# A change to a kernel

A Trainium2 kernel in raw Bass for eight cores. Each change is traced through the code before it is run; then its result is given, and at the end why.

## The inputs

From the reference program:

~~~python
kernel_name = 'mk_prb_d1_jaxref_1024_94cc3e'
def setup_inputs(seed: int = 0):
    np.random.seed(seed)
    _w = jnp.asarray
    def _L0_attn_setup():
        import jax, jax.numpy as jnp
        import numpy as np
        D_MODEL = 1024
        OMEGA_DIM = 64
        VQ_CODES = 256
        VQ_DIM = 64
        N_PARAMS = OMEGA_DIM * (OMEGA_DIM - 1) // 2
        TRIU_R, TRIU_C = np.triu_indices(OMEGA_DIM, k=1)
        RMS_EPS = 1e-06
        NORM_EPS = 1e-12
        def _normalize(v):
            n = jnp.linalg.norm(v, axis=-1, keepdims=True)
            return v / jnp.maximum(n, NORM_EPS)
        def _rmsnorm(x, w):
            ms = jnp.mean(x * x, axis=-1, keepdims=True)
            return x * jax.lax.rsqrt(ms + RMS_EPS) * w
        key = jax.random.key(seed)
        ks = jax.random.split(key, 12)
        B, L = (16, 4096)
        s = 0.02
        return {'x': jax.random.normal(ks[0], (B, L, D_MODEL), jnp.float32), 'omega_proj_w': jax.random.normal(ks[1], (N_PARAMS, D_MODEL), jnp.float32) * s, 'omega_proj_b': jnp.zeros((N_PARAMS,), jnp.float32), 'omega_out_w': jax.random.normal(ks[2], (D_MODEL, OMEGA_DIM), jnp.float32) * s, 'omega_out_b': jnp.zeros((D_MODEL,), jnp.float32), 'vq_proj_in_w': jax.random.normal(ks[3], (VQ_DIM, D_MODEL), jnp.float32) * s, 'vq_proj_in_b': jnp.zeros((VQ_DIM,), jnp.float32), 'vq_proj_out_w': jax.random.normal(ks[4], (D_MODEL, VQ_DIM), jnp.float32) * s, 'vq_proj_out_b': jnp.zeros((D_MODEL,), jnp.float32), 'codebook': jax.random.normal(ks[5], (VQ_CODES, VQ_DIM), jnp.float32), 'omega_mix': jnp.float32(0.1), 'vq_mix': jnp.float32(0.05), 'norm_w': jnp.ones((D_MODEL,), jnp.float32)}
    _L0_attn_in = _L0_attn_setup()
    def _L0_ffn_setup():
        import jax, jax.numpy as jnp
        import numpy as np
        def _binarize(w):
            alpha = jax.lax.stop_gradient(jnp.mean(jnp.abs(w), axis=1, keepdims=True))
            bw = alpha * jnp.sign(w)
            return w + jax.lax.stop_gradient(bw - w)
        key = jax.random.key(seed)
        k1, k2, k3, k4, k5 = jax.random.split(key, 5)
        D, H = (1024, 4096)
        x = jax.random.normal(k1, (64, 196, D), dtype=jnp.float32)
        w1 = jax.random.normal(k2, (H, D), dtype=jnp.float32) * 0.02
        b1 = jax.random.normal(k3, (H,), dtype=jnp.float32) * 0.02
        w2 = jax.random.normal(k4, (D, H), dtype=jnp.float32) * 0.02
        b2 = jax.random.normal(k5, (D,), dtype=jnp.float32) * 0.02
        return {'x': x, 'w1': w1, 'b1': b1, 'w2': w2, 'b2': b2}
    _L0_ffn_in = _L0_ffn_setup()
    _d = {
        "L0_attn_x": _L0_attn_in["x"],
        "L0_attn_omega_proj_w": _L0_attn_in["omega_proj_w"],
        "L0_attn_omega_proj_b": _L0_attn_in["omega_proj_b"],
        "L0_attn_omega_out_w": _L0_attn_in["omega_out_w"],
        "L0_attn_omega_out_b": _L0_attn_in["omega_out_b"],
        "L0_attn_vq_proj_in_w": _L0_attn_in["vq_proj_in_w"],
        "L0_attn_vq_proj_in_b": _L0_attn_in["vq_proj_in_b"],
        "L0_attn_vq_proj_out_w": _L0_attn_in["vq_proj_out_w"],
        "L0_attn_vq_proj_out_b": _L0_attn_in["vq_proj_out_b"],
        "L0_attn_codebook": _L0_attn_in["codebook"],
        "L0_attn_omega_mix": _L0_attn_in["omega_mix"],
        "L0_attn_vq_mix": _L0_attn_in["vq_mix"],
        "L0_attn_norm_w": _L0_attn_in["norm_w"],
        "L0_ffn_w1": _L0_ffn_in["w1"],
        "L0_ffn_b1": _L0_ffn_in["b1"],
        "L0_ffn_w2": _L0_ffn_in["w2"],
        "L0_ffn_b2": _L0_ffn_in["b2"],
    }
    _x0 = _d["L0_attn_x"]
    _d["L0_attn_x"] = jax.random.normal(jax.random.fold_in(jax.random.key(seed), 1), (16, 4096, 1024), dtype=_x0.dtype)
    del _x0
    return _d
~~~

## The kernel

This version passes the check below. Parts that the changes do not touch are left out, as marked.

~~~python
import dataclasses
import numpy as np
import concourse.bass as bass
import concourse.mybir as mybir
from concourse.bass_utils import run_bass_kernel_spmd
from contextlib import ExitStack
F32 = mybir.dt.float32
BF16 = mybir.dt.bfloat16
FP8 = mybir.dt.float8e4
ALU = mybir.AluOpType
AF = mybir.ActivationFunctionType
AX = mybir.AxisListType
B, L, D, H = 16, 4096, 1024, 4096
NCORE = 8
NB = B // NCORE
TCORE = NB * L
NGRP = TCORE // 128
NTILE = TCORE // 512
OD, VQN, VQD = 64, 256, 64
LN_EPS = 1e-5
RMS_EPS = 1e-6
NDEF = 4
LAG = 14
NOP = 35
PREP_O = {1: (8, 16), 2: (28, 32), 3: (32, 40), 4: (43, 51), 5: (54, 62)}
PREP_H = {2: (16, 28), 4: (40, 43), 5: (51, 54), 6: (62, 64)}
MEAN_AT = {2: 5, 6: 1}
TTR_O = {(2, 6): (0, 3), (2, 7): (3, 6), (3, 0): (30, 33),
         (6, 2): (0, 3), (6, 3): (3, 6), (6, 4): (6, 9), (6, 5): (9, 12), (6, 6): (12, 15), (6, 7): (15, 18)}
TTR_H = {3: (6, 30), 7: (18, 33)}
CHAIN_AT = {3: 1, 7: 0}
ALPHA_AT = {0: 0, 4: 1, 8: 2, 12: 3, 16: 4, 19: 5, 22: 6, 25: 7}
XN_AT = {0: 0, 5: 1, 14: 2, 21: 3}
SQ_AT = {8: 0, 15: 1, 22: 2, 29: 3}
LIE_AT = {3: 0, 10: 1, 17: 2, 24: 3}
def bc(ap, parts, free):
    return dataclasses.replace(ap, ap=[[0, parts]] + list(free))
def ramp_h1():
    order = []
    for i in range(32 + LAG):
        if i < 32:
            order.append((0, i))
        if i >= LAG:
            order.append((1, i - LAG))
    return order
RAMP = ramp_h1()
def z_order():
    order = []
    for t in range(NDEF, NTILE):
        order += [(t, j) for j in range(4)]
        if 9 <= t < 9 + NDEF:
            order += [(t - 9, j) for j in range(4)]
    return order
ZN = {tj: n for n, tj in enumerate(z_order())}
def rc(g):
    return 8 * (g // 4) + g % 4
def nmc(g):
    return rc(g) + 4
def h1_seq(t, m):
    if t < 2:
        return RAMP.index((t, m))
    return 32 * t + m
def signs_by(i):
    if i < LAG:
        return i + 5
    return min(64, LAG + 5 + (7 * (i - LAG)) // 5)
def o2_bank(o):
    if o < 6:
        return (3, 4, 5, 6, 7, 2)[o]
    return 3 + o % 2
def build_program():
    nc = bass.Bass("TRN2", target_bir_lowering=False)
    def din(name, shape):
        return nc.dram_tensor(name, shape, F32, kind="ExternalInput").ap()
    x_h = din("x", [TCORE, D])
    out_h = nc.dram_tensor("out", [TCORE, D], F32, kind="ExternalOutput").ap()
    w1_h = din("w1t", [32, 128, D])
    w2_h = din("w2t", [32, 128, D])
    b1_h = din("b1c", [128, 32])
    b2_h = din("b2", [1, D])
    gam_h = din("gam", [1, D])
    opw_h = din("opwz", [32, 96, D])
    opb_h = din("opbz", [96, 32])
    vqw_h = din("vqw", [VQD, D])
    vqb_h = din("vqb", [VQD, 1])
    stack_h = din("owstack", [128, D])
    rows_h = din("obrows", [2, D])
    cbT_h = din("cbT", [VQD, VQN])
    cbz_h = din("cbz", [128, 2 * 128])
    mix_h = din("mix", [1, 2])
    eye_h = din("eyef", [128, 128])
    rev_h = din("rev", [1, VQN])
    ctx = ExitStack()
    def sb(name, shape, dtp):
        return ctx.enter_context(nc.sbuf_tensor(name, shape, dtp))
    s1T = sb("s1T", [128, 32 * D], FP8)
    s2T = sb("s2T", [128, 32 * D], FP8)
    g0 = sb("g0", [128, 32 * 512], BF16)
    g1 = sb("g1", [128, 32 * 512], BF16)
    xn_a = sb("xn_a", [128, 8 * 512], BF16)
    am_reg = sb("am_reg", [128, 8 * 512], BF16)
    xbr = sb("xbr", [128, 2 * D], F32)
    xnb = sb("xnb", [128, 2 * D], BF16)
    pring = sb("pring", [128, 3 * D], F32)
    wreg = sb("wreg", [128, 6 * D], F32)
    acc = sb("acc", [128, D], F32)
    xh = sb("xh", [65, 5 * 512], BF16)
    stt = sb("stt", [128, 2 * NGRP], F32)
    eyef = sb("eyef_s", [128, 128], F32)
    ones128 = sb("ones128", [128, 128], F32)
    alpha1 = sb("alpha1", [128, 32], F32)
    b1c = sb("b1c_s", [128, 32], F32)
    konst = sb("konst", [128, 4], F32)
    st6 = sb("st6", [128, 2 * 12], F32)
    mv = sb("mv", [128, 4 * 2], F32)
    ve = sb("ve", [128, 4], F32)
    ms = sb("ms", [128, 4], F32)
    ve2 = sb("ve2", [128, 4], F32)
    rstd2 = sb("rstd2", [128, 4], F32)
    nmrs = sb("nmrs", [128, 1], F32)
    mixr = sb("mixr", [128, 2], F32)
    cbz = sb("cbz_s", [128, 2 * 128], F32)
    cbT = sb("cbT_s", [64, VQN], F32)
    cbn = sb("cbn", [128, 2], F32)
    opb_s = sb("opb_s", [96, 32], F32)
    P = sb("P", [96, 32], F32)
    vqb_s = sb("vqb_s", [64, 1], F32)
    vqc = sb("vqc", [64, 1], F32)
    vqs = sb("vqs", [1, 1], F32)
    vqn = sb("vqn", [1, 1], F32)
    mx = sb("mx", [1, 1], F32)
    sc_c = sb("sc_c", [128, 2], F32)
    ohc = sb("ohc", [128, 2], F32)
    km1 = sb("km1", [128, 65], F32)
    km2 = sb("km2", [2, 65], F32)
    U = sb("U", [64, 64], F32)
    omg = sb("omg", [64, 64], F32)
    om2 = sb("om2", [64, 64], F32)
    gt = sb("gt", [64, 64], F32)
    def over(base, name, shape, dtp, off):
        return nc.alloc_sbuf_tensor_at(name, shape, dtp, offset=nc.lookup_mloc(base).addr + off)
    zbuf = over(g1, "zbuf", [128, 4 * D], F32, 0)
    preb = over(g1, "preb", [128, 2 * D], F32, 16384)
    tmp = over(g1, "tmp", [128, 2 * 512], F32, 24576)
    junk = over(g1, "junk", [128, D], BF16, 28672)
    rowS = over(g1, "rowS", [1, VQN], F32, 30720)
    rev = over(g1, "rev_s", [1, VQN], F32, 31744)
    xnb_x = over(g1, "xnb_x", [128, 2 * D], BF16, 24576)
    xn_b = over(am_reg, "xn_b", [128, 8 * 512], BF16, 0)
    alpha2 = over(am_reg, "alpha2", [128, D], F32, 0)
    Mb = [over(am_reg, f"Mb{b}", [65, D], BF16, 4096 + 2048 * b) for b in range(2)]
    gamma_rep = over(wreg, "gamma_rep", [128, D], F32, 8192)
    b2_rep = over(wreg, "b2_rep", [128, D], F32, 12288)
    wab = over(wreg, "wab", [128, 8 * 128], F32, 12288)
    KB = [ctx.enter_context(nc.psum_tensor(f"K{i}", [128, 512], F32)) for i in range(8)]
    def sem(name):
        return ctx.enter_context(nc.semaphore(name))
    ld_p = [sem(f"ld_p{i}") for i in range(3)]
    ld_w = [sem(f"ld_w{i}") for i in range(4)]
    ld_q = [sem(f"ld_q{i}") for i in range(5)]
    ld_xb = [sem(f"ld_xb{i}") for i in range(2)]
    ld_tr = [sem(f"ld_tr{i}") for i in range(4)]
    ld_z = [sem(f"ld_z{i}") for i in range(4)]
    ld_d = [sem(f"ld_d{i}") for i in range(3)]
    ld_op = [sem(f"ld_op{i}") for i in range(4)]
    ld_eye = sem("ld_eye"); ld_b1 = sem("ld_b1"); ld_gb = sem("ld_gb"); ld_small = sem("ld_small")
    ld_late = sem("ld_late")
    st = [sem(f"st{j}") for j in range(4)]
    st_d = [sem(f"st_d{i}") for i in range(3)]
    pe_h1 = sem("pe_h1"); pe_o2 = sem("pe_o2"); pe_al = sem("pe_al"); pe_a2 = sem("pe_a2")
    pe_lie = sem("pe_lie"); pe_g1 = sem("pe_g1"); pe_ch = sem("pe_ch"); pe_fin = sem("pe_fin")
    act_sgn = sem("act_sgn"); act_gelu = sem("act_gelu"); act_xh = sem("act_xh")
    act_xn = sem("act_xn"); act_sq = sem("act_sq"); act_xnb = sem("act_xnb")
    dve_init = sem("dve_init"); dve_red = sem("dve_red"); dve_al = sem("dve_al"); dve_mv = sem("dve_mv")
    dve_nmr = sem("dve_nmr"); dve_acc = sem("dve_acc"); dve_ev = sem("dve_ev")
    dve_y = sem("dve_y"); dve_pre = sem("dve_pre"); dve_z = sem("dve_z"); dve_hs = sem("dve_hs")
    dve_hm = sem("dve_hm"); dve_ttr = sem("dve_ttr"); dve_par = sem("dve_par"); dve_ch = sem("dve_ch")
    dve_mb = sem("dve_mb"); dve_cbn = sem("dve_cbn")
    pool_rs = sem("pool_rs"); pool_r2 = sem("pool_r2"); pool_cbn = sem("pool_cbn"); pool_vq = sem("pool_vq")
    def xn_of(t):
        return xn_b if t == 1 else xn_a
    def g_of(t):
        return g1 if t == 1 else g0
    def xh_of(t):
        s = t if t < NDEF else NDEF
        return xh[:, 512 * s: 512 * (s + 1)]
    def ystage(t, j):
        if t < 2:
            return wslot(j)
        return zbuf[:, D * j: D * (j + 1)]
    def xslot(t, j):
        if t < NDEF:
            e = (4 * t + j) % 3
            return pring[:, D * e: D * (e + 1)]
        return zbuf[:, D * j: D * (j + 1)]
    def wslot(i):
        r = (0, 1, 4, 5)[i % 4]
        return wreg[:, D * r: D * (r + 1)]
    def op_ring(e):
        return wslot(e)
    def pslot(g):
        if g == 3:
            return preb[:, 0:D]
        if 4 <= g < 8:
            return zbuf[:, D * (g - 4): D * (g - 3)]
        return pring[:, D * (g % 3): D * (g % 3 + 1)]
    def rowbuf(t, j):
        if t < 2 and j >= 2:
            return xnb_x[:, D * (j - 2): D * (j - 1)]
        return xnb[:, D * (j % 2): D * (j % 2 + 1)]
    def p_landed(g):
        if 3 <= g < 8:
            return ld_q[g - 3], 16
        return ld_p[g % 3], 16 if g < 3 else 16 * ((g - 8) // 3 + 2)
    def sync_prog(sy):
        def prep_load(g):
            if 8 <= g < 11:
                sy.wait_ge(dve_acc, 8)
            elif g >= 11:
                sy.wait_ge(dve_acc, g - 2)
            sy.dma_start(out=pslot(g), in_=x_h[128 * g: 128 * (g + 1), :]).then_inc(p_landed(g)[0], 16)
        issued = {"x": 8}
        def prep_upto(last):
            for g in range(issued["x"], min(last + 1, NGRP)):
                prep_load(g)
            issued["x"] = max(issued["x"], last + 1)
        def xb_load(t, j):
            if 4 * t + j >= 10:
                sy.wait_ge(act_xnb, 4 * t + j - 1)
            sy.dma_start(out=xbr[:, D * (j % 2): D * (j % 2 + 1)],
                         in_=x_h[512 * t + 128 * j: 512 * t + 128 * (j + 1), :]).then_inc(ld_xb[j % 2], 16)
        def w_load(i):
            if i >= 4:
                sy.wait_ge(act_sgn, i - 3)
                sy.wait_ge(dve_red, i - 3)
            src = w1_h[i, :, :] if i < 32 else w2_h[i - 32, :, :]
            sy.dma_start(out=wslot(i), in_=src).then_inc(ld_w[i % 4], 16)
        def z_load(t, j):
            sy.wait_ge(st[j], 16 * t)
            sy.dma_start(out=zbuf[:, D * j: D * (j + 1)],
                         in_=x_h[512 * t + 128 * j: 512 * t + 128 * (j + 1), :]).then_inc(ld_z[j], 16)
        def turn(t, j):
            sy.wait_ge(act_xnb, 4 * t + j + 1)
            if t >= 2:
                sy.wait_ge(pe_h1, 32 * t)
            sy.dma_start_transpose(out=xn_of(t)[:].rearrange("p (c q) -> p c q", c=8)[:, :, 128 * j: 128 * (j + 1)],
                                   in_=rowbuf(t, j)).then_inc(ld_tr[j], 16)
        def def_load(d, j):
            e = 4 * d + j
            if e >= 3:
                sy.wait_ge(st_d[e % 3], 16 * (e // 3))
            else:
                sy.wait_ge(dve_acc, NGRP)
            sy.dma_start(out=xslot(d, j),
                         in_=x_h[512 * d + 128 * j: 512 * d + 128 * (j + 1), :]).then_inc(ld_d[e % 3], 16)
        def op_load(b, i):
            e = NOP * b + i
            if e < 4:
                sy.wait_ge(st[e], 32)
            elif (e - 4) % NOP < 33:
                sy.wait_ge(dve_ttr, 33 * ((e - 4) // NOP) + (e - 4) % NOP + 1)
            else:
                sy.wait_ge(pe_fin, (e - 4) // NOP + 1)
            slot = op_ring(e)
            if i < 32:
                sy.dma_start(out=slot[0:96, :], in_=opw_h[i, :, :]).then_inc(ld_op[e % 4], 16)
            elif i == 32:
                sy.dma_start(out=slot[0:64, :], in_=vqw_h[:, :]).then_inc(ld_op[e % 4], 16)
            elif i == 33:
                sy.dma_start(out=slot, in_=stack_h[:, :]).then_inc(ld_op[e % 4], 16)
            else:
                sy.dma_start(out=slot[0:2, :], in_=rows_h[:, :]).then_inc(ld_op[e % 4], 16)
        for g in range(4):
            prep_load(g)
        for i in range(4):
            w_load(i)
        for j in range(4):
            turn(0, j)
        for g in range(4, 8):
            prep_load(g)
        for i in range(4, 64):
            w_load(i)
            if 17 <= i < 21:
                turn(1, i - 17)
            if i == 50:
                prep_upto(10)
        xb_load(2, 0)
        xb_load(2, 1)
        for t in range(1, NTILE):
            if 2 <= t < NTILE - 1:
                xb_load(t + 1, 0)
                xb_load(t + 1, 1)
            if t >= NDEF:
                z_load(t, 2)
            if t in PREP_H:
                for g in range(*PREP_H[t]):
                    prep_upto(g + 3 if t == 2 else g + 2)
            if t >= NDEF:
                z_load(t, 3)
            if t == 2:
                sy.wait_ge(pe_o2, 16)
                sy.dma_start(out=rev[:, :], in_=rev_h[:, :]).then_inc(ld_late, 16)
                sy.dma_start(out=cbT[:, :], in_=cbT_h[:, :]).then_inc(ld_late, 16)
            if t in (2, 6):
                for i in range(4):
                    op_load(t // 4, i)
            if t in TTR_H:
                for i in range(TTR_H[t][0] + 4, min(TTR_H[t][1] + 4, NOP)):
                    op_load(t // 4, i)
            if 9 <= t < 9 + NDEF:
                for j in range(3):
                    def_load(t - 9, j)
            if t >= 2 and t < NTILE - 1:
                turn(t + 1, 0)
                xb_load(t + 1, 2)
                turn(t + 1, 1)
                xb_load(t + 1, 3)
            for u in range(8):
                if t in PREP_O and u < PREP_O[t][1] - PREP_O[t][0]:
                    prep_upto(PREP_O[t][0] + u + (3 if t == 1 else 2))
                if t >= 2 and t < NTILE - 1 and u == 0:
                    turn(t + 1, 2)
                    turn(t + 1, 3)
                if t == 1 and u == 5:
                    turn(2, 0)
                    xb_load(2, 2)
                if t == 1 and u == 6:
                    turn(2, 1)
                    xb_load(2, 3)
                if (t, u) in TTR_O:
                    for i in range(*TTR_O[(t, u)]):
# ... lines 332 to 337 left out
            if t == 1:
                turn(2, 2)
                turn(2, 3)
    def gpsimd_prog(g):
        def rs(gg):
            c = gg % 4
            g.wait_ge(dve_mv, gg + 1)
            g.tensor_tensor(ve[:, c: c + 1], mv[:, 2 * c + 1: 2 * c + 2], konst[:, 0:1], ALU.add)
            g.drain()
            g.tensor_tensor(stt[:, rc(gg): rc(gg) + 1], ve[:, c: c + 1], konst[:, 1:2], ALU.pow).then_inc(pool_rs, 1)
        def r2(n):
            c = n % 4
            g.wait_ge(act_sq, n + 1)
            g.tensor_tensor(ve2[:, c: c + 1], ms[:, c: c + 1], konst[:, 2:3], ALU.add)
            g.drain()
            g.tensor_tensor(rstd2[:, c: c + 1], ve2[:, c: c + 1], konst[:, 1:2], ALU.pow).then_inc(pool_r2, 1)
        def store(t, j):
            if t < NDEF:
                g.wait_ge(dve_ev, 8 * t + 2 * j + 2)
            else:
                g.wait_ge(dve_y, 8 * (t - NDEF) + 2 * j + 2)
            g.dma_start(out=out_h[512 * t + 128 * j: 512 * t + 128 * (j + 1), :],
                        in_=ystage(t, j)).then_inc(st[j], 16)
        def store_def(d, j):
            e = 4 * d + j
            g.wait_ge(dve_z, ZN[(d, j)] + 1)
            g.wait_ge(st[j], 16 * (d + 1))
            g.dma_start(out=out_h[512 * d + 128 * j: 512 * d + 128 * (j + 1), :],
                        in_=xslot(d, j), accum_op=ALU.add).then_inc(st_d[e % 3], 16)
# ... lines 367 to 426 left out
    def bc_cols(tl, col, n):
        a = tl[:, col: col + 1]
        return dataclasses.replace(a, ap=[list(a.ap[0]), [0, n]])
    def tensor_prog(t_):
# ... lines 431 to 446 left out
        def o2_unit(t, u):
# ... lines 448 to 450 left out
            if o < 8:
                t_.wait_ge(dve_ev, o - 5)
            else:
                t_.wait_ge(dve_ev, o - 1)
            bank = KB[o2_bank(o)]
            for k in range(32):
                if u == 0:
                    t_.wait_ge(act_gelu, h1_seq(t, k) + 1)
                mm = t_.matmul(bank[:, :], gsrc[:, 512 * k + 128 * j: 512 * k + 128 * (j + 1)],
                               s2T[:, D * k + 512 * hf: D * k + 512 * (hf + 1)],
                               start=(k == 0), stop=(k == 31))
            mm.then_inc(pe_o2, 1)
        def lie(t, j):
            n = ZN[(t, j)]
            if n >= 1:
                t_.wait_ge(dve_pre, n)
            if t == 7 and j == 0:
                t_.wait_ge(dve_hm, 2)
            t_.wait_ge(act_xh, t + 1)
            t_.wait_ge(dve_mb, t // 8 + 1)
            w = xh_of(t)[0:65, 128 * j: 128 * (j + 1)]
            M = Mb[t // 8]
            t_.matmul(KB[5][:, :], w, M[0:65, 0:512], start=True, stop=True)
            t_.matmul(KB[6][:, :], w, M[0:65, 512:1024], start=True, stop=True).then_inc(pe_lie, 1)
        def mean_rows(b):
            t_.wait_ge(dve_hs, b + 1)
            if b == 1:
                t_.wait_ge(dve_pre, ZN[(6, 3)] + 1)
            t_.matmul(KB[5][:, :], ones128[:, :], acc[:, 0:512], start=True, stop=True)
            t_.matmul(KB[6][:, :], ones128[:, :], acc[:, 512:1024], start=True, stop=True).then_inc(pe_g1, 1)
        def chain(b, step):
            mb = KB[7]
# ... lines 483 to 524 left out
        t_.wait_ge(dve_init, 2)
        for i in range(32 + LAG):
            if i < 32:
                h1(0, i)
            if i in ALPHA_AT:
                q = ALPHA_AT[i]
                t_.wait_ge(dve_red, 4 * q + 4)
                if q >= 2:
                    t_.wait_ge(dve_al, q - 1)
                t_.matmul(KB[6 + q % 2][:, :], ones128[:, :], wab[:, 512 * (q % 2): 512 * (q % 2 + 1)],
                          start=True, stop=True).then_inc(pe_al, 1)
            if i >= LAG:
                h1(1, i - LAG)
        t_.wait_ge(dve_al, 8)
        for k in range(32):
            t_.wait_ge(act_sgn, 33 + k)
            for o in range(5):
                j, hf = o // 2, o % 2
                mm = t_.matmul(KB[o2_bank(o)][:, :], g0[:, 512 * k + 128 * j: 512 * k + 128 * (j + 1)],
                               s2T[:, D * k + 512 * hf: D * k + 512 * (hf + 1)],
                               start=(k == 0), stop=(k == 31))
                if k == 31:
                    mm.then_inc(pe_o2, 1)
        t_.wait_ge(act_gelu, 64)
        for k in range(32):
# ... lines 550 to 553 left out
            mm = t_.matmul(KB[2][:, :], g0[:, 512 * k + 256: 512 * k + 384],
                           s2T[:, D * k + 512: D * k + 1024], start=(k == 0), stop=(k == 31))
        mm.then_inc(pe_o2, 1)
        o2_unit(0, 6)
# ... lines 558 to 575 left out
    def vector_prog(v):
        done = {"acc": 0}
        def stats(g):
            x = pslot(g)
            s = st6[:, 12 * (g % 2): 12 * (g % 2 + 1)]
            c = g % 4
            v.wait_ge(*p_landed(g))
            v.bn_stats(s[:, 0:6], x[:, 0:512])
            v.bn_stats(s[:, 6:12], x[:, 512:1024])
            v.drain()
            if g >= 4:
                v.wait_ge(pool_rs, g - 3)
            v.bn_aggr(mv[:, 2 * c: 2 * c + 2], s).then_inc(dve_mv, 1)
        def shift(g):
            c = g % 4
            v.wait_ge(pool_rs, g + 1)
            v.scalar_tensor_tensor(stt[:, nmc(g): nmc(g) + 1], mv[:, 2 * c: 2 * c + 1], -1.0,
                                   stt[:, rc(g): rc(g) + 1], ALU.mult, ALU.mult).then_inc(dve_nmr, 1)
        def accum(g):
            if g % 32 == 0:
                v.tensor_scalar(acc[:], pslot(g), stt[:, rc(g): rc(g) + 1], None, ALU.mult).then_inc(dve_acc, 1)
            else:
                v.scalar_tensor_tensor(acc[:], pslot(g), stt[:, rc(g): rc(g) + 1], acc[:],
                                       ALU.mult, ALU.add).then_inc(dve_acc, 1)
            v.drain()
        def accum_to(last):
            for g in range(done["acc"], last + 1):
                shift(g)
                accum(g)
            done["acc"] = last + 1
        def prep(g):
            stats(g)
            accum_to(g - 1)
        def red(i):
            q = i // 4
            v.wait_ge(ld_w[i % 4], 16 * (i // 4 + 1))
            if q >= 2:
                v.wait_ge(pe_al, q - 1)
            v.tensor_reduce(wab[:, 128 * (i % 8): 128 * (i % 8 + 1)],
                            wslot(i).rearrange("p (h c) -> p h c", c=8),
                            axis=AX.X, op=ALU.add, apply_absolute_value=True).then_inc(dve_red, 1)
        def diag(q):
            v.wait_ge(pe_al, q + 1)
            if q == 0:
                v.wait_ge(ld_eye, 16)
            for r in range(4):
                i = 4 * q + r
                dd = v.scalar_tensor_tensor(wab[:, 128 * (i % 8): 128 * (i % 8 + 1)],
                                            KB[6 + q % 2][:, 128 * r: 128 * (r + 1)], 1.0 / D, eyef[:, :],
                                            ALU.mult, ALU.mult, accum_out=alpha1[:, i: i + 1])
            dd.then_inc(dve_al, 1)
        def w2abs(kp):
            i = 32 + 2 * kp
            v.wait_ge(ld_w[i % 4], 16 * (i // 4 + 1))
            v.wait_ge(ld_w[i % 4 + 1], 16 * (i // 4 + 1))
            if kp == 0:
                lo, n, dst = 0, 2, 3
            elif kp % 2 == 0:
                lo, n, dst = 0, 3, 3
            else:
                lo, n, dst = 3, 3, 2
            v.tensor_reduce(wreg[:, D * dst: D * (dst + 1)],
                            wreg[:, D * lo: D * (lo + n)].rearrange("p (r d) -> p d r", r=n),
                            axis=AX.X, op=ALU.add, apply_absolute_value=True).then_inc(dve_red, 2)
            v.drain()
        def ev(o):
            t, u = o // 8, o % 8
# ... lines 643 to 645 left out
            if t < NDEF:
                if t in (1, 3) and hf == 0:
                    v.wait_ge(st[j], 16 * t)
                dst = ystage(t, j)[:, s]
            else:
                dst = tmp[:, 512 * (o % 2): 512 * (o % 2 + 1)]
            v.scalar_tensor_tensor(dst, KB[o2_bank(o)][:, :], 1.0, alpha2[:, s],
                                   ALU.mult, ALU.mult).then_inc(dve_ev, 1)
        def add_z(o):
            t, u = o // 8, o % 8
            j, hf = u // 2, u % 2
            if t >= NDEF:
                zz = zbuf[:, D * j + 512 * hf: D * j + 512 * hf + 512]
                v.tensor_tensor(zz, zz, tmp[:, 512 * (o % 2): 512 * (o % 2 + 1)], ALU.add).then_inc(dve_y, 1)
        def pre(n):
            v.wait_ge(act_xn, n + 1)
            v.wait_ge(pe_lie, n + 1)
            b = D * (n % 2)
            v.tensor_tensor(preb[:, b: b + 512], preb[:, b: b + 512], KB[5][:, :], ALU.add)
            v.tensor_tensor(preb[:, b + 512: b + D], preb[:, b + 512: b + D], KB[6][:, :],
                            ALU.add).then_inc(dve_pre, 1)
        def fin(t, j):
            n = ZN[(t, j)]
            pb = preb[:, D * (n % 2): D * (n % 2 + 1)]
            xs = xslot(t, j)
            v.wait_ge(pool_r2, n + 1)
            if n == 0:
                v.wait_ge(ld_gb, 32)
            v.scalar_tensor_tensor(pb, pb, rstd2[:, n % 4: n % 4 + 1], gamma_rep[:], ALU.mult, ALU.mult)
            v.drain()
            v.tensor_tensor(xs, xs, pb, ALU.add)
            v.drain()
            v.tensor_tensor(xs, xs, b2_rep[:], ALU.add).then_inc(dve_z, 1)
        def hsum(b):
            v.tensor_reduce(nmrs[:, :], stt[:, 64 * b: 64 * (b + 1)].rearrange(
                "p (t a j) -> p t a j", a=2, j=4)[:, :, 1, :], axis=AX.XY, op=ALU.add)
            v.drain()
            v.tensor_scalar(acc[:], acc[:], nmrs[:, 0:1], None, ALU.add).then_inc(dve_hs, 1)
        def hm(b):
            v.wait_ge(pe_g1, b + 1)
            v.tensor_scalar(acc[:, 0:512], KB[5][:, :], 1.0 / L, None, ALU.mult)
            v.tensor_scalar(acc[:, 512:1024], KB[6][:, :], 1.0 / L, None, ALU.mult).then_inc(dve_hm, 1)
            v.drain()
        def ttr(b, i):
            e = NOP * b + i
            r = op_ring(e)
            v.wait_ge(ld_op[e % 4], 16 * (e // 4 + 1))
            n = 96 if i < 32 else 64
            dst = P[:, i: i + 1] if i < 32 else vqc[:, 0:1]
            v.scalar_tensor_tensor(r[0:n, :], r[0:n, :], 1.0, acc[0:n, :], ALU.mult, ALU.mult,
                                   accum_out=dst).then_inc(dve_ttr, 1)
        def params(b):
            v.drain()
            if b == 0:
                v.wait_ge(ld_small, 96)
            v.tensor_tensor(P[:, :], P[:, :], opb_s[:, :], ALU.add)
            v.tensor_tensor(vqc[:, :], vqc[:, :], vqb_s[:, :], ALU.add).then_inc(dve_par, 1)
        def cb_norm():
            v.wait_ge(ld_small, 96)
            for u in range(2):
                cc = v.scalar_tensor_tensor(tmp[:, 0:64], cbz[:, 128 * u + 64: 128 * u + 128], 1.0,
                                            cbz[:, 128 * u + 64: 128 * u + 128],
                                            ALU.mult, ALU.mult, accum_out=cbn[:, u: u + 1])
                v.drain()
            cc.then_inc(dve_cbn, 1)
        def cb_norm_inv():
            v.wait_ge(pool_cbn, 1)
            v.tensor_scalar_max(cbn[:, :], cbn[:, :], 1e-12)
            v.drain()
            v.reciprocal(cbn[:, :], cbn[:, :])
            v.drain()
        def chain(b, step):
            mb = KB[7]
# ... lines 719 to 725 left out
            if step == 1:
                v.wait_ge(pool_vq, b + 1)
                v.tensor_scalar_max(vqn[:, :], vqs[:, :], 1e-12)
                v.tensor_tensor(omg[:, :], U[:, :], mb[0:64, 128:192], ALU.subtract)
                v.drain()
                v.reciprocal(vqn[:, :], vqn[:, :])
                v.tensor_tensor(gt[:, :], eyef[0:64, 0:64], omg[:, :], ALU.subtract)
                v.drain()
                v.tensor_scalar(rowS[:, :], mb[0:1, 256:512], vqn[:, 0:1], None, ALU.mult)
                v.drain()
                v.reduce_max(mx[:, :], rowS[:, :], axis=AX.X)
                v.drain()
                v.scalar_tensor_tensor(rowS[:, :], rowS[:, :], mx[:, 0:1], rev[:, :], ALU.is_ge, ALU.mult)
                v.drain()
                v.reduce_max(mx[:, :], rowS[:, :], axis=AX.X)
                v.drain()
                v.tensor_scalar(rowS[:, :], rev[:, :], mx[:, 0:1], None, ALU.is_equal).then_inc(dve_ch, 1)
            if step == 2:
                v.tensor_copy(om2[:, :], mb[0:64, 192:256])
                v.scalar_tensor_tensor(gt[:, :], mb[0:64, 192:256], -0.5, gt[:, :], ALU.mult, ALU.add)
                v.tensor_copy(ohc[:, :], mb[:, 68:70]).then_inc(dve_ch, 1)
            if step == 3:
                v.drain()
                v.scalar_tensor_tensor(gt[:, :], mb[0:64, 0:64], 1.0 / 6.0, gt[:, :], ALU.mult, ALU.add)
                v.drain()
                v.tensor_scalar(km1[0:64, 0:64], gt[:, :], mixr[0:64, 0:1], None, ALU.mult)
                v.tensor_scalar(km1[64:128, 64:65], mb[64:128, 72:73], mixr[64:128, 1:2], None,
                                ALU.mult).then_inc(dve_ch, 1)
            if step == 4:
                v.wait_ge(pe_fin, b + 1)
                v.tensor_copy(Mb[b][0:65, 0:512], KB[5][0:65, :])
                v.tensor_copy(Mb[b][0:65, 512:1024], KB[6][0:65, :]).then_inc(dve_mb, 1)
        v.memset(konst[:, 0:1], LN_EPS)
        v.memset(konst[:, 1:2], -0.5)
        v.memset(konst[:, 2:3], RMS_EPS)
        v.drain()
        v.memset(konst[:, 3:4], 0.5).then_inc(dve_init, 1)
        v.memset(ones128[:], 1.0)
        v.memset(km1[:], 0.0)
        v.memset(km2[:], 0.0)
        v.memset(xh[64:65, :], 1.0)
        v.drain()
        v.memset(nmrs[:], 0.0).then_inc(dve_init, 1)
        stats(0)
        for g in range(1, 4):
            stats(g)
            shift(g - 1)
        shift(3)
        for i in range(4):
            red(i)
        accum(0)
        diag(0)
        accum(1)
        for i in range(4, 8):
            red(i)
        diag(1)
        stats(4)
        for g in range(5, 8):
            stats(g)
            shift(g - 1)
        shift(7)
        for i in range(8, 12):
            red(i)
        diag(2)
        accum(2)
        accum(3)
        for i in range(12, 16):
            red(i)
        diag(3)
        for g in range(4, 8):
            accum(g)
        done["acc"] = 8
        for i in range(16, 32):
            red(i)
            if i % 4 == 3:
                diag(i // 4)
        v.drain()
        for kp in range(16):
            w2abs(kp)
        v.wait_ge(pe_a2, 1)
        v.tensor_scalar(alpha2[:, 0:512], KB[0][:, :], 1.0 / H, None, ALU.mult)
        v.tensor_scalar(alpha2[:, 512:1024], KB[1][:, :], 1.0 / H, None, ALU.mult)
        v.drain()
        for o in range(7):
            ev(o)
        for t in range(1, NTILE):
            if t >= 2:
                ev(8 * t - 1)
                v.drain()
                add_z(8 * t - 1)
                if 9 <= t - 1 < 9 + NDEF:
                    fin(t - 10, 3)
            if t == 2:
                for g in range(*PREP_H[2]):
                    prep(g)
            if t == 3:
                cb_norm()
                for i in range(*TTR_H[3]):
                    ttr(0, i)
                cb_norm_inv()
            if t >= NDEF:
                for j in range(4):
                    if t in PREP_H and j < PREP_H[t][1] - PREP_H[t][0]:
                        prep(PREP_H[t][0] + j)
                    if t == 7:
                        for i in range(18 + 4 * j, min(22 + 4 * j, 33)):
                            ttr(1, i)
                    pre(ZN[(t, j)])
                    if j >= 1:
                        fin(t, j - 1)
                fin(t, 3)
                if t == 6:
                    accum_to(63)
                    hsum(1)
                if t == 7:
                    params(1)
            for u in range(8):
                o = 8 * t + u - 1
                if u >= 1 or t == 1:
                    ev(o)
                v.drain()
                if u >= 1:
                    add_z(o)
                if t in MEAN_AT and u == MEAN_AT[t]:
                    hm(t // 4)
                if (t, u) in TTR_O:
                    for i in range(*TTR_O[(t, u)]):
                        ttr(t // 4, i)
                if t == 3 and u == 0:
                    params(0)
                if t in CHAIN_AT and 0 <= u - CHAIN_AT[t] < 5:
                    chain(t // 4, u - CHAIN_AT[t])
                if t in PREP_O and u < PREP_O[t][1] - PREP_O[t][0]:
                    prep(PREP_O[t][0] + u)
                if t == 2 and u == 4:
                    accum_to(31)
                    hsum(0)
                if 9 <= t < 9 + NDEF:
                    if u % 2 == 1:
                        pre(ZN[(t - 9, u // 2)])
                    elif u >= 2:
                        fin(t - 9, u // 2 - 1)
        o = 8 * NTILE - 1
        ev(o)
        v.drain()
        add_z(o)
    def scalar_prog(s):
        def sgn(i):
            s.wait_ge(ld_w[i % 4], 16 * (i // 4 + 1))
            dst = s1T[:, D * i: D * (i + 1)] if i < 32 else s2T[:, D * (i - 32): D * (i - 31)]
            src = wslot(i)
            s.activation(dst, src, AF.Sign, saturate=False).then_inc(act_sgn, 1)
        def gelu(t, m):
            q = h1_seq(t, m)
            s.wait_ge(pe_h1, q + 1)
            if t == 0 and m % 4 == 0:
                s.wait_ge(dve_al, m // 4 + 1)
            if t == 0 and m == 0:
                s.wait_ge(ld_b1, 16)
            if t == 1 and m == 0:
                s.wait_ge(dve_acc, 8)
            s.activation(g_of(t)[:, 512 * m: 512 * (m + 1)], KB[q % 3][:, :], AF.Gelu,
                         bias=b1c[:, m: m + 1], scale=alpha1[:, m: m + 1]).then_inc(act_gelu, 1)
        def rows(t, j):
            n = 4 * t + j
            if t < 2:
                src = pslot(n)
            else:
                src = xbr[:, D * (j % 2): D * (j % 2 + 1)]
                s.wait_ge(ld_xb[j % 2], 16 * (2 * (t - 2) + j // 2 + 1))
            s.wait_ge(dve_nmr, n + 1)
            if t == 1 or n in (8, 9):
                s.wait_ge(ld_tr[j], 16 * t)
            if n >= 10:
                s.wait_ge(ld_tr[(n - 2) % 4], 16 * ((n - 2) // 4 + 1))
            s.activation(rowbuf(t, j), src, AF.Identity, bias=stt[:, nmc(n): nmc(n) + 1],
                         scale=stt[:, rc(n): rc(n) + 1]).then_inc(act_xnb, 1)
        def head(t):
            for j in range(4):
                s.wait_ge(ld_tr[j], 16 * (t + 1))
            if t > NDEF:
                s.wait_ge(pe_lie, ZN[(t - 1, 3)] + 1)
            s.activation(xh_of(t)[0:64, :], xn_of(t)[0:64, 0:512], AF.Identity).then_inc(act_xh, 1)
        def xn(t, j):
            n = ZN[(t, j)]
            gg = 4 * t + j
            if t < NDEF:
                e = 4 * t + j
                s.wait_ge(ld_d[e % 3], 16 * (e // 3 + 1))
            else:
                s.wait_ge(ld_z[j], 16 * (t - NDEF + 1))
                s.wait_ge(dve_nmr, gg + 1)
            if n >= 2:
                s.wait_ge(dve_z, n - 1)
            s.activation(preb[:, D * (n % 2): D * (n % 2 + 1)], xslot(t, j), AF.Identity,
                         bias=stt[:, nmc(gg): nmc(gg) + 1],
                         scale=stt[:, rc(gg): rc(gg) + 1]).then_inc(act_xn, 1)
        def sq(t, j):
            n = ZN[(t, j)]
            s.wait_ge(dve_pre, n + 1)
            if n >= 4:
                s.wait_ge(pool_r2, n - 3)
            s.drain()
            s.activation(junk[:, :], preb[:, D * (n % 2): D * (n % 2 + 1)], AF.Square, scale=1.0 / 32.0,
                         accum_out=ms[:, n % 4: n % 4 + 1]).then_inc(act_sq, 1)
        s.wait_ge(dve_init, 1)
        s.activation(ms[:, 0:1], konst[:, 0:1], AF.Square)
        for j in range(4):
            rows(0, j)
        for i in range(32 + LAG):
            for w in range(signs_by(i - 1) if i else 0, signs_by(i)):
                sgn(w)
            if i < 32:
                gelu(0, i)
            if i == 2:
                head(0)
            if 9 <= i < 13:
                rows(1, i - 9)
            if i >= LAG:
                gelu(1, i - LAG)
            if i == LAG + 1:
                head(1)
        for w in range(signs_by(31 + LAG), 64):
            sgn(w)
        for j in range(4):
            rows(2, j)
        for t in range(2, NTILE):
            head(t)
            for m in range(32):
                if t >= NDEF and m in XN_AT:
                    xn(t, XN_AT[m])
                gelu(t, m)
                if t >= NDEF and m in SQ_AT:
                    sq(t, SQ_AT[m])
            if t < NTILE - 1:
                rows(t + 1, 0)
                rows(t + 1, 1)
            if 9 <= t < 9 + NDEF:
                xn(t - 9, 0)
                xn(t - 9, 1)
            if t < NTILE - 1:
                rows(t + 1, 2)
                rows(t + 1, 3)
            if 9 <= t < 9 + NDEF:
                d = t - 9
                sq(d, 0)
                xn(d, 2)
                sq(d, 1)
                xn(d, 3)
                sq(d, 2)
                sq(d, 3)
    with nc.Block() as block:
        @block.tensor
        def _(eng):
            tensor_prog(eng)
        @block.vector
        def _(eng):
            vector_prog(eng)
        @block.scalar
        def _(eng):
            scalar_prog(eng)
        @block.sync
        def _(eng):
            sync_prog(eng)
        @block.gpsimd
        def _(eng):
            gpsimd_prog(eng)
    return nc, ctx
def _lay_upper(rows, width):
    r, c = np.triu_indices(OD, k=1)
    full = np.zeros((OD, OD, width), dtype=np.float32)
    full[r, c] = rows.reshape(OD * (OD - 1) // 2, width)
    outp = np.zeros((32, 96, width), dtype=np.float32)
    outp[:, 0:64] = full[:, 32:64].transpose(1, 0, 2)
    outp[:, 64:96] = full[0:32, 0:32].transpose(1, 0, 2)
    return outp
def kernel(**inputs):
    def f32(key):
        return np.ascontiguousarray(np.asarray(inputs[key], dtype=np.float32))
# ... lines 1005 to 1039 left out
~~~

## The check

Each version is built for the chip and then run in the instruction-level simulator with its race detector on. The run must end, and the outputs must be finite and agree with the reference within bounds. A version can fail by a data race, a semaphore race, a deadlock, NaN or inf, wrong values, a read of memory that it has not written, or a refusal by the build. The simulator fills memory that was never written with NaN and refuses most reads of bytes that still belong to an earlier tile. The race detector takes semaphore waits and drains, with what follows from them, as order. Queue order serves between TensorE's matmuls and transposes, except in the row-tile case below; on another engine it does not order a compute instruction's write after an earlier compute instruction's read, whatever the distance. It also counts as data races, when nothing orders them, two engines on one PSUM bank and 32-partition quadrant, reads included; two matmuls from different row tiles of one tiling mode into one bank and quadrant; and two Pool instructions in which different Q7 cores both read or both write the same 16 partitions, the cores being counted from each operand's start partition. A wait on an engine's compute instruction covers its earlier compute instructions. Most reads of SBUF or PSUM bytes last written under another tensor's name are refused, padding included.

## Change 1, to the kernel above

~~~diff
--- before.py
+++ after.py
@@ -20,7 +20,7 @@
 LN_EPS = 1e-5
 RMS_EPS = 1e-6
 NDEF = 4
-LAG = 14
+LAG = 6
 NOP = 35
 PREP_O = {1: (8, 16), 2: (28, 32), 3: (32, 40), 4: (43, 51), 5: (54, 62)}
 PREP_H = {2: (16, 28), 4: (40, 43), 5: (51, 54), 6: (62, 64)}
@@ -29,7 +29,7 @@
          (6, 2): (0, 3), (6, 3): (3, 6), (6, 4): (6, 9), (6, 5): (9, 12), (6, 6): (12, 15), (6, 7): (15, 18)}
 TTR_H = {3: (6, 30), 7: (18, 33)}
 CHAIN_AT = {3: 1, 7: 0}
-ALPHA_AT = {0: 0, 4: 1, 8: 2, 12: 3, 16: 4, 19: 5, 22: 6, 25: 7}
+ALPHA_AT = {0: 0, 5: 1, 8: 2, 10: 3, 12: 4, 15: 5, 17: 6, 20: 7}
 XN_AT = {0: 0, 5: 1, 14: 2, 21: 3}
 SQ_AT = {8: 0, 15: 1, 22: 2, 29: 3}
 LIE_AT = {3: 0, 10: 1, 17: 2, 24: 3}
@@ -63,7 +63,7 @@
 def signs_by(i):
     if i < LAG:
         return i + 5
-    return min(64, LAG + 5 + (7 * (i - LAG)) // 5)
+    return min(64, LAG + 5 + (8 * (i - LAG)) // 5)
 def o2_bank(o):
     if o < 6:
         return (3, 4, 5, 6, 7, 2)[o]
@@ -145,7 +145,9 @@
     junk = over(g1, "junk", [128, D], BF16, 28672)
     rowS = over(g1, "rowS", [1, VQN], F32, 30720)
     rev = over(g1, "rev_s", [1, VQN], F32, 31744)
-    xnb_x = over(g1, "xnb_x", [128, 2 * D], BF16, 24576)
+    x1buf = over(s2T, "x1buf", [128, 4 * D], F32, 8192)
+    xnb_x = over(s2T, "xnb_x", [128, 2 * D], BF16, 24576)
+    x0last = over(s2T, "x0last", [128, D], F32, 28672)
     xn_b = over(am_reg, "xn_b", [128, 8 * 512], BF16, 0)
     alpha2 = over(am_reg, "alpha2", [128, D], F32, 0)
     Mb = [over(am_reg, f"Mb{b}", [65, D], BF16, 4096 + 2048 * b) for b in range(2)]
@@ -200,9 +202,9 @@
         return wslot(e)
     def pslot(g):
         if g == 3:
-            return preb[:, 0:D]
+            return x0last[:, :]
         if 4 <= g < 8:
-            return zbuf[:, D * (g - 4): D * (g - 3)]
+            return x1buf[:, D * (g - 4): D * (g - 3)]
         return pring[:, D * (g % 3): D * (g % 3 + 1)]
     def rowbuf(t, j):
         if t < 2 and j >= 2:
@@ -276,12 +278,14 @@
             w_load(i)
         for j in range(4):
             turn(0, j)
-        for g in range(4, 8):
-            prep_load(g)
+            prep_load(4 + j)
         for i in range(4, 64):
             w_load(i)
-            if 17 <= i < 21:
-                turn(1, i - 17)
+            if i == 7:
+                for j in range(3):
+                    turn(1, j)
+            if i == 9:
+                turn(1, 3)
             if i == 50:
                 prep_upto(10)
         xb_load(2, 0)
@@ -773,32 +777,32 @@
         shift(3)
         for i in range(4):
             red(i)
-        accum(0)
-        diag(0)
-        accum(1)
-        for i in range(4, 8):
-            red(i)
-        diag(1)
         stats(4)
         for g in range(5, 8):
             stats(g)
             shift(g - 1)
+        diag(0)
         shift(7)
-        for i in range(8, 12):
-            red(i)
-        diag(2)
-        accum(2)
-        accum(3)
-        for i in range(12, 16):
-            red(i)
-        diag(3)
-        for g in range(4, 8):
-            accum(g)
-        done["acc"] = 8
-        for i in range(16, 32):
-            red(i)
-            if i % 4 == 3:
-                diag(i // 4)
+        for q in range(1, 3):
+            for i in range(4 * q, 4 * q + 4):
+                red(i)
+            diag(q)
+            accum(2 * q - 2)
+            accum(2 * q - 1)
+        for q in range(3, 8):
+            for i in range(4 * q, 4 * q + 4):
+                red(i)
+            if q == 3:
+                accum(4)
+                accum(5)
+            else:
+                diag(q - 1)
+                v.drain()
+            if q == 4:
+                accum(6)
+                accum(7)
+                done["acc"] = 8
+        diag(7)
         v.drain()
         for kp in range(16):
             w2abs(kp)
@@ -874,6 +878,8 @@
             s.wait_ge(ld_w[i % 4], 16 * (i // 4 + 1))
             dst = s1T[:, D * i: D * (i + 1)] if i < 32 else s2T[:, D * (i - 32): D * (i - 31)]
             src = wslot(i)
+            if i == 40:
+                s.wait_ge(dve_acc, 8)
             s.activation(dst, src, AF.Sign, saturate=False).then_inc(act_sgn, 1)
         def gelu(t, m):
             q = h1_seq(t, m)
@@ -882,8 +888,6 @@
                 s.wait_ge(dve_al, m // 4 + 1)
             if t == 0 and m == 0:
                 s.wait_ge(ld_b1, 16)
-            if t == 1 and m == 0:
-                s.wait_ge(dve_acc, 8)
             s.activation(g_of(t)[:, 512 * m: 512 * (m + 1)], KB[q % 3][:, :], AF.Gelu,
                          bias=b1c[:, m: m + 1], scale=alpha1[:, m: m + 1]).then_inc(act_gelu, 1)
         def rows(t, j):
@@ -932,15 +936,21 @@
         s.activation(ms[:, 0:1], konst[:, 0:1], AF.Square)
         for j in range(4):
             rows(0, j)
+        for i in range(4):
+            sgn(i)
+        rows(1, 0)
+        sgn(4)
+        rows(1, 1)
+        rows(1, 2)
         for i in range(32 + LAG):
-            for w in range(signs_by(i - 1) if i else 0, signs_by(i)):
+            for w in range(signs_by(i - 1) if i else 5, signs_by(i)):
                 sgn(w)
             if i < 32:
                 gelu(0, i)
-            if i == 2:
+            if i == 1:
+                rows(1, 3)
+            if i == 4:
                 head(0)
-            if 9 <= i < 13:
-                rows(1, i - 9)
             if i >= LAG:
                 gelu(1, i - LAG)
             if i == LAG + 1:
~~~

### Trace

1. Hunks, in order.
- LAG 14→6: alters RAMP, h1_seq, the ramp loops, and head(1) to i=7.
- ALPHA_AT: the eight alpha matmuls into KB6/KB7 now come after h1(0,i) for i=0,5,8,10,12,15,17,20.
- signs_by: slope 8/5.
- x1buf, xnb_x and x0last are laid over s2T. pslot(3) moves from preb to x0last, pslot(4..7) from zbuf to x1buf.
- sync: prep_load(4+j) interleaves with turn(0,j). turn(1,0..2) follow w_load(7), turn(1,3) follows w_load(9).
- vector: stats 4..7 come before diag(0); red, diag and accum are reordered.
- scalar: `dve_acc >= 8` moves from gelu(1,0) to sgn(40). rows(1,*) move early, head(0) to i=4.

2. Bytes. s2T is FP8, 32·1024 = 32768 bytes per partition. x1buf covers 8192–24576, xnb_x 24576–28672, x0last 28672–32768, which ends exactly at the end. sgn(i) for i≥32 writes bytes 1024·(i−32), so sgn(40) is the first to touch 8192. All offsets are 4-byte aligned, and nothing else is allocated.

3. Who frees those bytes before sgn(40)? signs_by(24)=11+28=39 and signs_by(25)=11+30=41, so sgn(40) is issued at i=25.
- Vector's stats and accum reads: `s.wait_ge(dve_acc, 8)` covers accum(7) and everything before it.
- ACT's own rows reads need more than queue order. rows(1,j) raises act_xnb, turn(1,j) waits for it, and head(1) at i=7 waits ld_tr[j]≥32 for every j. That chain orders the rows reads, rows(0,3) included, before i=25.
- The transposes' reads of xnb_x (sgn 56..59) are closed by the same ld_tr≥32.
- sgn writes every byte of each 1024-byte row under the name s2T before PE waits `act_sgn, 33 + k`, so no old name remains.

4. The wait removed from gelu(1,0). It protected zbuf, preb and the old xnb_x inside g1. The early x tiles no longer use g1; zbuf, preb, tmp and junk are first used after the t=1 pass. No early DMA lands in g1. Nothing is left to protect.

5. Are the moved rows fed? rows(1,0) waits dve_nmr≥5 (shift(4)), and stats(4) behind it waited for the load. `ld_tr[j] >= 16` frees xnb from turn(0,j). rows(1,1) and rows(1,2) need shift(5) and shift(6), both before diag(0). rows(1,3) needs shift(7), after diag(0), and sits after gelu(0,1). diag(0) needs pe_al≥1, which PE raises after h1(0,0) and red(3); neither needs rows(1,3).

6. Sync start: can it block? prep_load(4..7) have no wait. turn(0,j) needs rows(0,j). w4..w7 need act_sgn 1..4 and dve_red 1..4; sgn(0..3) precede rows(1,0), and red(0..3) precede stats(4). turn(1,1) needs sgn(4) done, and w4 was issued earlier. w8 and w9 need dve_red 5 and 6, and sgn(5) at i=1 after gelu(0,0), which needs dve_al≥1. turn(1,3) then meets rows(1,3) at i=1. No cycle appears.

7. First alpha groups. gelu(0,4) needs dve_al≥2, hence alpha 1 after h1(0,5), which needs dve_red≥8. If h1 reuses banks q%3 with a wait on gelu q−3 (its body is left out), h1(0,5) needs gelu(0,2), which dve_al≥1 allows. alpha 2 (i=8) needs dve_red≥12; w11 needs act_sgn≥8 (sgn(7) at i=3). h1(0,8) is q=10 and needs gelu q=7, which is (1,0), at i=6. gelu(0,8) comes after that, with dve_al≥3.

8. Middle, where diag lags one group. red(16..19) precede diag(3). w19 needs act_sgn≥16: sgn(15) is issued at i=10, before gelu(0,12) demands dve_al≥4. red(20..23) precede diag(4): w23 needs sgn(19), issued at i=12 ahead of gelu(0,12), while diag(4) is first demanded at gelu(0,16). red(24..27) need sgn(23) at i=15; red(28..31) need sgn(27) at i=17. diag(5) is demanded at gelu(0,20), diag(6) at gelu(0,24).

9. End of the ramp. alpha 7 at i=20 needs dve_red≥32 and dve_al≥6, both reachable. sgn(36) at i=23 needs w36, hence dve_red≥33, which is w2abs(0) after diag(7); that waits only for PE i=20. signs_by(37)=60, and 60..63 follow the loop. For each k, sgn(32+k) falls after gelu(0,k): sgn(32) at i=20, sgn(59) at i=37. The o2 wait on act_sgn therefore covers its g0 operand. The ACT gelu order equals RAMP's.

10. Same-engine hazards on Vector.
- stats(4) rewrites mv column 0 after shift(0): the `v.drain()` in stats precedes bn_aggr. st6 halves are separated by the same drain.
- wab has two halves. red(8) follows diag(0) with accum drains between; red(12) follows diag(1), and red(16) diag(2), likewise. red(20) and red(24) follow diag(3) and diag(4) with the added `v.drain()`.
- PE's reads of wab are closed by pe_al≥q−1 in red and pe_al≥q+1 in diag.
- diag(7) is drained before w2abs writes wreg slot 3.

11. Banks. The alpha matmul waits dve_al≥q−1 before rewriting KB6/KB7, so PE never meets diag's read there. The h1 ring stays on KB0..2.

12. Is ld_tr ambiguous now? turn(1,0) may raise ld_tr[0] before PE has taken its own wait for tile 0; that wait is in the left-out part of tensor_prog. Partial counts are the danger the Trainium skill names for two DMAs sharing a semaphore. Here rows(1,0) waited for the full 16 before act_xnb let turn(1,0) issue, so only turn(0,0) can bring the value to 16. head(0) at i=4 comes after all four of those waits on ACT itself. The two transposes of one slot are never in flight together.

13. Remaining places. accum order 0..7 is kept, so prep_load(8)'s dve_acc≥8 still means the same. xn_b gets no new writer; turn(1,j) only comes earlier. alpha2 over xn_b waits pe_a2, whose matmul lies in left-out lines that the diff leaves alone. Parts of chain, o2_unit and gpsimd_prog are also unseen, and the change does not edit them.

14. Weighing. No fault was found. The riskiest new access is sgn(40..63) writing s2T over x1buf, xnb_x and x0last; `s.wait_ge(dve_acc, 8)` together with head(1)'s `ld_tr >= 32` closes it. The remaining risk is the unseen ld_tr wait in h1 being judged a semaphore race. The forecast is that the version passes.

Verdict before the run: it passes the check (chance of passing: 82 in 100).

### Result

The version passed the check. It also gave the right result on a Trainium2 chip.

## Why change 1 passed

A near version failed with a data race:

~~~text
RaceCondition: Single-core race (core 0)
WRITE(wab_58) without proper synchronization with prior op WRITE(wab_58) which is DVE instruction #90, but this WRITE is only synchronized with DVE instructions through #86.
Prior Instruction I-10076 : DVE TensorScalarPtr out=[dt.float32@wab_58_set:[[1024, 128], [1, 128]], dt.float32@alpha1_set+16:[[32, 128], [1, 1]]] in=[dt.float32@K6_set:[[512, 128], [1, 128]], 0.0009765625, dt.float32@eyef_s_set:[[128, 128], [1, 128]]] op0=AluOpType.mult reverse0=False op1=AluOpType.mult reverse1=False apply_transpose=False is_tensor_scalar_addr=False is_scalar_tensor_tensor=True is_tensor_tensor_scan=False negate_second_output=False 
[cut]
~~~

From that version to this one:

~~~diff
--- before.py
+++ after.py
@@ -798,4 +798,5 @@
             else:
                 diag(q - 1)
+                v.drain()
             if q == 4:
                 accum(6)
~~~

The easiest place to break was the reordered Vector ramp. `diag(q - 1)` now runs after the reductions of group q, so diag(4) writes wab slots 0..3 directly before red(24..27) overwrite them. The line that keeps this right is the `v.drain()` after `diag(q - 1)`.

In the near version that line is missing. Its message names a write of wab after DVE instruction #90, which reads K6 and writes `alpha1_set+16`: diag(4) with i=16, wab slot 0. The part of the message printed here does not name the later write; by the counts below it is red(24), whose slot is 24 % 8 = 0.

Its own waits reach less far. `ld_w` for tile 24 follows w_load's `dve_red` wait of 21, which is red(20). Counting red(20) to red(23) and then diag(4) gives #86 to #90, which fits "only synchronized with DVE instructions through #86".

In the kernel before the change, red(20) came after diag(4), so that same load wait covered diag(4). The reordering removed this cover. The earlier groups have the drains inside accum, and diag(7) has the drain before w2abs.

The deciding rule comes from the check and the message: on Vector only waits and drains order these writes.

The trace in hindsight. The forecast was right. Step 10 decided it: it pairs red(20) and red(24) with diag(3) and diag(4) and cites the added `v.drain()`. Step 4 is wrong on one point: the removed `dve_acc` wait protected pslot(3..7) in preb and zbuf, but not the old xnb_x, whose last readers are the transposes turn(1,2) and turn(1,3); head(1)'s `ld_tr` waits covered those before gelu(1,24) reached its bytes. Its conclusion that nothing is left to protect stands. Step 10 does not list the pair red(28) after diag(5), which the same drain closes, nor does it note that the load wait covered diag(4) in the old order. Step 14 ranked another access as riskiest. Step 7 rested on a bank wait in left-out lines and said so. Steps 12 and 14 left open whether an unseen ld_tr wait is a semaphore race; the passing check settles that it reports none.

To carry over. When reductions and the diagonal extracts that share a two-half scratch buffer are reordered on the Vector engine, recheck which wait or drain separates each rewrite of a half from its last writer, since a load's wait on a later reduction may have been the only cover.
